# A change to a kernel

A Trainium2 kernel in raw Bass. Each change is traced through the code before it is run; then its result is given, and at the end why.

## The kernel

This version passes the check below.

~~~python
from contextlib import ExitStack
import concourse.bass as bass
import numpy as np
from concourse import mybir
F32 = mybir.dt.float32
BF16 = mybir.dt.bfloat16
F16 = mybir.dt.float16
I32 = mybir.dt.int32
ALU = mybir.AluOpType
ACT = mybir.ActivationFunctionType
AX = mybir.AxisListType
P = 128
B, F, E, U = 2048, 39, 64, 128
D, H1, H2 = 16, 512, 256
TB = 128
NB = 2 * TB
STEPS = B // NB
ROWS = 1000
CH = 8
KP = ROWS // CH
N_ONEHOT = 12
PAIRS = N_ONEHOT // 2
PARTS = 3
J = 3
EG = 22
PITCH = J * EG
KT = J * F
UNITS = EG // 2
ORDER = [(g // 2, g % 2, j) for g in range(EG) for j in range(J) if g + EG * j < E]
QUADS = len(ORDER) // 4
FIRST_OF_UNIT = [min(n for n, o in enumerate(ORDER) if o[0] == u) for u in range(UNITS)] + [E]
SQ = 3
OHR = 3
JOBS = [
    (1, "look", (0, 0)), (1, "look", (0, 1)), (2, "mlp", 0),
    (3, "look", (1, 0)), (3, "look", (1, 1)), (4, "mlp", 1),
    (5, "look", (2, 0)), (5, "look", (2, 1)), (6, "mlp", 2),
    (7, "look", (3, 0)), (7, "look", (3, 1)), (8, "mlp", 3),
    (9, "look", (4, 0)), (9, "look", (4, 1)),
    (10, "look", (5, 0)), (10, "look", (5, 1)),
]
LOOKS = 2 * PAIRS
MLP_READS = [2, 4, 6, 7]
MLPS = MLP_READS[-1]
def build(nc, tables, ids, ids_by_field, dense_t, w_t, w1, b1, w2, b2, w3, out):
    with ExitStack() as ctx:
        def sb(name, shape, dt):
            return ctx.enter_context(nc.sbuf_tensor(name, shape, dt))
        def pb(name, shape, dt):
            return ctx.enter_context(nc.psum_tensor(name, shape, dt))
        def sem(name):
            return ctx.enter_context(nc.semaphore(name))
        x = [sb(f"x{k}", [P, F * PITCH], F32) for k in range(4)]
        x_slots = [t[:, :].rearrange("p (f c) -> p f c", c=PITCH) for t in x]
        idx = [sb(f"idx{k}", [P, F], I32) for k in range(4)]
        idb = sb("idb", [KP, N_ONEHOT, NB], I32)
        idh = [sb(f"idh{k}", [KP, N_ONEHOT, NB], F16) for k in range(2)]
        onehot = [sb(f"onehot{k}", [KP, CH, 2, NB], BF16) for k in range(OHR)]
        shared = sb("shared", [P, max(N_ONEHOT * CH * E, UNITS * 2 * NB)], F32)
        stage = shared[0:KP, 0:N_ONEHOT * CH * E].rearrange("p (f c e) -> p f c e", f=N_ONEHOT, c=CH)
        xt = shared[0:KT, 0:UNITS * 2 * NB].rearrange("p (u g b) -> p u g b", u=UNITS, g=2)
        table = sb("table", [KP, N_ONEHOT, CH, PARTS, E], BF16)
        row_no = sb("row_no", [KP, CH], F32)
        wj = [sb(f"wj{j}", [KT, U], F32) for j in range(J)]
        ident = sb("ident", [P, P], F32)
        ones = sb("ones", [P, P], F32)
        sq = [sb(f"sq{k}", [P, 4 * NB], F32) for k in range(SQ)]
        acc = [sb(f"acc{k}", [P, 4 * NB], F32) for k in range(2)]
        z = [sb(f"z{k}", [P, NB], F32) for k in range(2)]
        dense = sb("dense", [P, B], F32)
        w1z = sb("w1z", [P, H1], F32)
        w1d = sb("w1d", [P, H1], F32)
        w2s = sb("w2s", [P, H1 // P, H2], F32)
        w3s = sb("w3s", [P, H2 // P], F32)
        b1s = sb("b1s", [P, H1 // P], F32)
        b2s = sb("b2s", [P, H2 // P], F32)
        h1 = sb("h1", [P, H1 // P, NB], F32)
        h2 = sb("h2", [P, H2 // P, NB], F32)
        y = [sb(f"y{k}", [1, NB], F32) for k in range(2)]
        delta = [pb(f"delta{k}", [P, 4 * NB], F32) for k in range(2)]
        turned = [pb(f"turned{k}", [P, 2, 2, TB], F32) for k in range(2)]
        side = [pb(f"side{k}", [P, 512], F32) for k in range(2)]
        idx_in = [sem(f"idx_in{k}") for k in range(4)]
        gathered = [sem(f"gathered{k}") for k in range(4)]
        idb_in = sem("idb_in")
        tables_in = [sem(f"tables_in{k}") for k in range(PAIRS)]
        wj_in = sem("wj_in")
        mlp_in = sem("mlp_in")
        stored = [sem(f"stored{k}") for k in range(2)]
        pads_zero = sem("pads_zero")
        ones_set = sem("ones_set")
        wj_zero = sem("wj_zero")
        dense_zero = sem("dense_zero")
        ident_set = sem("ident_set")
        rows_set = sem("rows_set")
        part1 = sem("part1")
        rest1 = sem("rest1")
        part2 = sem("part2")
        split = sem("split")
        cast = sem("cast")
        hot = sem("hot")
        looked = sem("looked")
        filled = sem("filled")
        turned_up = sem("turned_up")
        xt_ready = sem("xt_ready")
        projected = sem("projected")
        squared = sem("squared")
        summed = sem("summed")
        z_ready = sem("z_ready")
        mlp_done = sem("mlp_done")
        mlp_read = sem("mlp_read")
        out_row = out.rearrange("b o -> o b")
        GATHERS = F - N_ONEHOT
        at_units = lambda s: s * UNITS
        at_quads = lambda s: s * QUADS
        at_sums = lambda s: s * (QUADS - 1)
        at_looks = lambda s: (s + 1) * LOOKS
        at_pairs = lambda s: (s + 1) * PAIRS
        at_mlps = lambda s: (s - 1) * 4
        at_reads = lambda s: (s - 1) * MLPS
        def wait(eng, semaphore, value):
            if not isinstance(value, int) or value > 0:
                eng.wait_ge(semaphore, value)
        def supersteps(eng, step, first, last):
            assert (last - first) % 2 == 1
            with eng.Fori(0, (last - first + 1) // 2) as i:
                for k in range(2):
                    step(i * 2 + (first + k), (first + k) % 2)
        with nc.Block() as block:
            @block.sync
            def _(sp):
                def load_idx(s, k):
                    sp.dma_start(idx[k][:, :], ids[bass.ds((s * 2 + k % 2) * TB, TB), :]).then_inc(idx_in[k], 16)
                def load_idb(s):
                    src = ids_by_field[:, bass.ds(s * NB, NB)]
                    sp.dma_start(idb[:, :, :], src.partition_broadcast(KP)).then_inc(idb_in, 16)
                load_idx(0, 0)
                load_idx(0, 1)
                load_idb(0)
                for k in range(PAIRS):
                    for q in (2 * k, 2 * k + 1):
                        sp.dma_start(stage[:, q, :, :], tables[q].rearrange("(p c) e -> p c e", c=CH)).then_inc(tables_in[k], 16)
                load_idx(1, 2)
                load_idx(1, 3)
                sp.wait_ge(cast, 2)
                load_idb(1)
                sp.wait_ge(wj_zero, J)
                for j in range(J):
                    sp.dma_start(wj[j][j:KT:J, :], w_t).then_inc(wj_in, 16)
                sp.dma_start(w1z[:, :], w1[0:P, :]).then_inc(mlp_in, 16)
                sp.wait_ge(dense_zero, 2)
                sp.dma_start(w1d[0:D, :], w1[P:P + D, :]).then_inc(mlp_in, 16)
                sp.dma_start(dense[0:D, :], dense_t).then_inc(mlp_in, 16)
                sp.dma_start(w2s[:, :, :], w2.rearrange("(k p) n -> p k n", p=P)).then_inc(mlp_in, 16)
                with nc.allow_non_contiguous_dma(reason="small vectors, once"):
                    sp.dma_start(w3s[:, :], w3.rearrange("(k p) o -> p (k o)", p=P)).then_inc(mlp_in, 16)
                    sp.dma_start(b1s[:, :], b1.rearrange("(k p) -> p k", p=P)).then_inc(mlp_in, 16)
                    sp.dma_start(b2s[:, :], b2.rearrange("(k p) -> p k", p=P)).then_inc(mlp_in, 16)
                def step(s, p):
                    for k in (2 * p, 2 * p + 1):
                        sp.wait_ge(gathered[k], (s - p) * (8 * GATHERS))
                        load_idx(s, k)
                    sp.wait_ge(cast, s * 2)
                    load_idb(s)
                supersteps(sp, step, 2, STEPS - 1)
                for k in range(2):
                    sp.wait_ge(stored[k], 16 * (STEPS // 2))
            @block.gpsimd
            def _(pool):
                def gather(s, p, first=False):
                    if not first:
                        pool.wait_ge(turned_up, at_units(s - 1))
                    for k in (2 * p, 2 * p + 1):
                        pool.wait_ge(idx_in[k], 16 if first else s * 8 + (16 - 8 * p))
                        if not first:
                            pool.nop(nofuse=True)
                        for f in range(N_ONEHOT, F):
                            pool.indirect_dma_start(
                                x_slots[k][:, f, 0:E], None, tables[f],
                                bass.IndirectOffsetOnAxis(idx[k][:, f:f + 1], 0),
                            ).then_inc(gathered[k], 16)
                pool.iota(row_no[:, :], [[1, CH]], base=0, channel_multiplier=CH,
                          allow_small_or_imprecise_dtypes=True).then_inc(rows_set, 1)
                pool.wait_ge(ones_set, 1)
                pool.affine_select(ident[:, :], ones[:, :], [[-1, P]], ALU.is_equal, 0.0,
                                   base=0, channel_multiplier=1).then_inc(ident_set, 1)
                gather(0, 0, first=True)
                gather(1, 1, first=True)
                supersteps(pool, gather, 2, STEPS - 1)
            @block.tensor
            def _(pe):
                def free_bank(s, n):
                    known = isinstance(s, int)
                    for back in range(3):
                        for m in reversed(range(n if back == 0 else len(JOBS))):
                            kind, what = JOBS[m][1:]
                            there = not known or (s - back >= 1 if kind == "mlp" else -1 <= s - back < STEPS - 1)
                            if m % 2 == n % 2 and there:
                                if kind == "look":
                                    pe.wait_ge(filled, at_looks(s - back) + 2 * what[0] + what[1] + 1)
                                else:
                                    pe.wait_ge(mlp_read, at_reads(s - back) + MLP_READS[what])
                                return
                def look_up(s, n, k, h):
                    free_bank(s, n)
                    if h == 0:
                        pe.wait_ge(hot, at_pairs(s) + k + 1)
                    if isinstance(s, int) and s == -1 and h == 0:
                        pe.wait_ge(split, k + 1)
                    for q in range(2):
                        for c in range(CH):
                            mm = pe.matmul(side[n % 2][:, q * PARTS * E:(q + 1) * PARTS * E],
                                           onehot[k % OHR][:, c, q, h * TB:(h + 1) * TB],
                                           table[:, 2 * k + q, c, :, :].rearrange("p r e -> p (r e)"),
                                           start=c == 0, stop=c == CH - 1)
                    mm.then_inc(looked, 1)
                def mlp(s, n, part, p):
                    if part == 0:
                        pe.wait_ge(z_ready, s)
                    else:
                        pe.wait_ge(mlp_read, at_reads(s) + MLP_READS[part - 1])
                    free_bank(s, n)
                    bank = side[n % 2]
                    if part < 2:
                        for m in range(2):
                            cols = slice((2 * part + m) * P, (2 * part + m + 1) * P)
                            o = bank[:, m * NB:(m + 1) * NB]
                            pe.matmul(o, w1z[:, cols], z[1 - p][:, :], start=True, stop=False)
                            mm = pe.matmul(o, w1d[:, cols], dense[:, bass.ds((s - 1) * NB, NB)],
                                           start=False, stop=True)
                    elif part == 2:
                        for m in range(2):
                            for k in range(H1 // P):
                                mm = pe.matmul(bank[:, m * NB:(m + 1) * NB], w2s[:, k, m * P:(m + 1) * P],
                                               h1[:, k, :], start=k == 0, stop=k == H1 // P - 1)
                    else:
                        for k in range(H2 // P):
                            mm = pe.matmul(bank[0:1, 0:NB], w3s[:, k:k + 1], h2[:, k, :],
                                           start=k == 0, stop=k == H2 // P - 1)
                    mm.then_inc(mlp_done, 1)
                def transpose(s, u, p):
                    if u == 0:
                        for k in (2 * p, 2 * p + 1):
                            pe.wait_ge(gathered[k], (s - p) * (8 * GATHERS) + 16 * GATHERS)
                        pe.wait_ge(filled, at_looks(s))
                    wait(pe, xt_ready, at_units(s) + (u - 1 if u >= 2 else 0))
                    for g in range(2):
                        for h in range(2):
                            e0 = 2 * u + g
                            mm = pe.transpose(turned[u % 2][0:KT, g, h, :], x[2 * p + h][:, e0:e0 + EG * (KT - 1) + 1:EG],
                                              ident[:, :])
                    mm.then_inc(turned_up, 1)
                def project(s, u):
                    pe.wait_ge(xt_ready, at_units(s) + u + 1)
                    for n in range(FIRST_OF_UNIT[u], FIRST_OF_UNIT[u + 1]):
                        _, g, j = ORDER[n]
                        quad = n // 4
                        if n % 4 == 0:
                            wait(pe, squared, at_quads(s) + quad - 1)
                        mm = pe.matmul(delta[quad % 2][:, (n % 4) * NB:(n % 4 + 1) * NB], wj[j][:, :],
                                       xt[:, u, g, :], start=True, stop=True)
                        if n % 4 == 3:
                            mm.then_inc(projected, 1)
                def step(s, p, look=True, run_mlp=True):
                    transpose(s, 0, p)
                    for u in range(UNITS):
                        if u + 1 < UNITS:
                            transpose(s, u + 1, p)
                        project(s, u)
                        for n, (at, kind, what) in enumerate(JOBS):
                            if at == u and kind == "look" and look:
                                look_up(s, n, *what)
                            if at == u and kind == "mlp" and run_mlp:
                                mlp(s, n, what, p)
                pe.wait_ge(pads_zero, 4)
                pe.wait_ge(ident_set, 1)
                for n, (_, kind, what) in enumerate(JOBS):
                    if kind == "look":
                        look_up(-1, n, *what)
                pe.wait_ge(wj_in, 16 * J)
                step(0, 0, run_mlp=False)
                pe.wait_ge(mlp_in, 16 * 7)
                supersteps(pe, step, 1, STEPS - 2)
                step(STEPS - 1, 1, look=False)
                for n, (_, kind, what) in enumerate(JOBS):
                    if kind == "mlp":
                        mlp(STEPS, n, what, 0)
            @block.scalar
            def _(act):
                def cast_ids(s, p, half):
                    cols = slice(0, 4) if half == 0 else slice(4, N_ONEHOT)
                    if half == 0:
                        act.wait_ge(idb_in, s * 16 + 16)
                        wait(act, hot, at_pairs(s - 2))
                    act.activation(idh[p][:, cols, :], idb[:, cols, :], ACT.Copy).then_inc(cast, 1)
                def copy_turned(s, u):
                    act.wait_ge(turned_up, at_units(s) + u + 1)
                    wait(act, projected, at_quads(s - 1) + (FIRST_OF_UNIT[u + 1] - 1) // 4 + 1)
                    act.activation(xt[:, u, :, :], turned[u % 2][0:KT, :, :, :].rearrange("p g h b -> p g (h b)"),
                                   ACT.Copy).then_inc(xt_ready, 1)
                def square(s, quad, p):
                    act.wait_ge(projected, at_quads(s) + quad + 1)
                    if quad == 0:
                        wait(act, z_ready, s - 1)
                        to = acc[p]
                    else:
                        wait(act, summed, at_sums(s) + quad - 1 - (SQ - 1))
                        to = sq[(quad - 1) % SQ]
                    act.activation(to[:, :], delta[quad % 2][:, :], ACT.Square).then_inc(squared, 1)
                def read_mlp(s, n, part, p):
                    act.wait_ge(mlp_done, at_mlps(s) + part + 1)
                    bank = side[n % 2]
                    if part < 3:
                        to, bias = ((h1, b1s), (h1, b1s), (h2, b2s))[part]
                        for m in range(2):
                            k = 2 * part + m if part < 2 else m
                            act.activation(to[:, k, :], bank[:, m * NB:(m + 1) * NB], ACT.Relu,
                                           bias=bias[:, k:k + 1]).then_inc(mlp_read, 1)
                    else:
                        wait(act, stored[1 - p], 8 * (s - 2 + p))
                        act.activation(y[1 - p][:, :], bank[0:1, 0:NB], ACT.Copy).then_inc(mlp_read, 1)
                        act.wait_ge(mlp_read, at_reads(s) + MLPS)
                        act.dma_start(out_row[:, bass.ds((s - 1) * NB, NB)], y[1 - p][:, :]).then_inc(stored[1 - p], 16)
                def step(s, p, look=True, run_mlp=True):
                    copy_turned(s, 0)
                    if look:
                        cast_ids(s + 1, 1 - p, 0)
                    for u in range(UNITS):
                        if u + 1 < UNITS:
                            copy_turned(s, u + 1)
                        if u == 0 and look:
                            cast_ids(s + 1, 1 - p, 1)
                        for quad in range(QUADS):
                            if FIRST_OF_UNIT[u] <= 4 * quad + 3 < FIRST_OF_UNIT[u + 1]:
                                square(s, quad, p)
                        for n, (at, kind, what) in enumerate(JOBS):
                            if at == u and kind == "mlp" and run_mlp:
                                read_mlp(s, n, what, p)
                cast_ids(0, 0, 0)
                cast_ids(0, 0, 1)
                for k in range(PAIRS):
                    pair = slice(2 * k, 2 * k + 2)
                    act.wait_ge(tables_in[k], 32)
                    act.activation(table[:, pair, :, 0, :], stage[:, pair, :, :], ACT.Copy).then_inc(part1, 1)
                    if k:
                        pair = slice(2 * k - 2, 2 * k)
                        act.wait_ge(rest1, k)
                        act.activation(table[:, pair, :, 1, :], stage[:, pair, :, :], ACT.Copy).then_inc(part2, 1)
                act.wait_ge(rest1, PAIRS)
                act.activation(table[:, N_ONEHOT - 2:N_ONEHOT, :, 1, :], stage[:, N_ONEHOT - 2:N_ONEHOT, :, :],
                               ACT.Copy).then_inc(part2, 1)
                step(0, 0, run_mlp=False)
                act.wait_ge(mlp_in, 16 * 7)
                supersteps(act, step, 1, STEPS - 2)
                step(STEPS - 1, 1, look=False)
                for n, (_, kind, what) in enumerate(JOBS):
                    if kind == "mlp":
                        read_mlp(STEPS, n, what, 0)
            @block.vector
            def _(dve):
                def make_hot(s, k, p):
                    dve.wait_ge(cast, (s + 1) * 2 + (1 if 2 * k + 2 <= 4 else 2))
                    wait(dve, looked, at_looks(s) + 2 * (k - OHR) + 2)
                    for c in range(CH):
                        ins = dve.tensor_scalar(onehot[k % OHR][:, c, :, :], idh[p][:, 2 * k:2 * k + 2, :],
                                                row_no[:, c:c + 1], None, ALU.is_equal)
                    ins.then_inc(hot, 1)
                def fill(s, n, k, h, p):
                    dve.wait_ge(looked, at_looks(s) + 2 * k + h + 1)
                    parts = side[n % 2][:, 0:2 * PARTS * E].rearrange("p (q r e) -> p q e r", q=2, r=PARTS)
                    dve.tensor_reduce(x_slots[2 * p + h][:, 2 * k:2 * k + 2, 0:E], parts, AX.X, ALU.add).then_inc(filled, 1)
                def add(s, quad, p):
                    if quad == 0:
                        return
                    dve.wait_ge(squared, at_quads(s) + quad + 1)
                    if quad > 1:
                        dve.wait_ge(summed, at_sums(s) + quad - 1)
                    dve.tensor_tensor(acc[p][:, :], acc[p][:, :], sq[(quad - 1) % SQ][:, :], ALU.add).then_inc(summed, 1)
                    if quad == QUADS - 1:
                        dve.wait_ge(summed, at_sums(s) + quad)
                        dve.tensor_reduce(z[p][:, :], acc[p][:, :].rearrange("p (e b) -> p b e", e=4), AX.X,
                                          ALU.add).then_inc(z_ready, 1)
                def step(s, p, look=True):
                    if look:
                        make_hot(s, 0, 1 - p)
                        make_hot(s, 1, 1 - p)
                    for u in range(UNITS):
                        for quad in range(QUADS):
                            if FIRST_OF_UNIT[u] <= 4 * quad + 3 < FIRST_OF_UNIT[u + 1]:
                                add(s, quad, p)
                        for n, (at, kind, what) in enumerate(JOBS):
                            if at == u and kind == "look" and look:
                                k, h = what
                                fill(s, n, k, h, 1 - p)
                                if h == 1 and k + 2 < PAIRS:
                                    make_hot(s, k + 2, 1 - p)
                dve.memset(ones[:, :], 1.0).then_inc(ones_set, 1)
                for j in range(J):
                    dve.memset(wj[j][:, :], 0.0).then_inc(wj_zero, 1)
                for t in x_slots:
                    dve.memset(t[:, :, E:PITCH], 0.0).then_inc(pads_zero, 1)
                dve.memset(w1d[:, :], 0.0).then_inc(dense_zero, 1)
                dve.memset(dense[:, :], 0.0).then_inc(dense_zero, 1)
                dve.wait_ge(rows_set, 1)
                make_hot(-1, 0, 0)
                make_hot(-1, 1, 0)
                for k in range(PAIRS + 1):
                    if k < PAIRS:
                        pair = slice(2 * k, 2 * k + 2)
                        dve.wait_ge(part1, k + 1)
                        dve.tensor_tensor(stage[:, pair, :, :], stage[:, pair, :, :], table[:, pair, :, 0, :],
                                          ALU.subtract).then_inc(rest1, 1)
                    if k:
                        pair = slice(2 * k - 2, 2 * k)
                        dve.wait_ge(part2, k)
                        dve.tensor_tensor(table[:, pair, :, 2, :], stage[:, pair, :, :], table[:, pair, :, 1, :],
                                          ALU.subtract).then_inc(split, 1)
                for n, (_, kind, what) in enumerate(JOBS):
                    if kind == "look":
                        k, h = what
                        fill(-1, n, k, h, 0)
                        if h == 1 and k + 2 < PAIRS:
                            make_hot(-1, k + 2, 0)
                step(0, 0)
                supersteps(dve, step, 1, STEPS - 2)
                step(STEPS - 1, 1, look=False)
def kernel(**inputs):
    import concourse.bacc as bacc
    from concourse.bass_utils import run_bass_kernel_spmd as run
    nc = bacc.Bacc("TRN2", target_bir_lowering=False, num_devices=1)
    arrays = {}
    def put(name, a):
        a = np.ascontiguousarray(a)
        arrays[name] = a
        return nc.dram_tensor(name, a.shape, mybir.dt.from_np(a.dtype), kind="ExternalInput").ap()
    small = [f for f in range(F) if inputs[f"tbl_{f}"].shape[0] == ROWS][:N_ONEHOT]
    slots = small + [f for f in range(F) if f not in small]
    ids = np.asarray(inputs["ids"])
    tables = [put(f"tbl_{f}", inputs[f"tbl_{f}"]) for f in slots]
    args = [
        put("ids", ids[:, slots]),
        put("ids_by_field", ids[:, small].T),
        put("dense_t", np.asarray(inputs["dense_ctx"]).T),
        put("w_t", np.asarray(inputs["L0_rec_inner_w"])[:, slots].T),
    ]
    args += [put(n, inputs[n]) for n in ("W_top1", "b_top1", "W_top2", "b_top2", "W_top3")]
    out = nc.dram_tensor("out", (B, 1), F32, kind="ExternalOutput").ap()
    build(nc, tables, *args, out)
    r = run(nc, [arrays], core_ids=[0])
    return r.results[0]["out"]
~~~

## The check

Each version is built for the chip and then run in the instruction-level simulator with its race detector on. The run must end, and the outputs must be finite and agree with the reference within bounds. A version can fail by a data race, a semaphore race, a deadlock, NaN or inf, wrong values, a read of memory that it has not written, or a refusal by the build. The simulator fills memory that was never written with NaN and refuses most reads of bytes that still belong to an earlier tile.

## Change 1, to the kernel above

~~~diff
--- before.py
+++ after.py
@@ -5,6 +5,7 @@
 F32 = mybir.dt.float32
 BF16 = mybir.dt.bfloat16
 F16 = mybir.dt.float16
+F32R = mybir.dt.float32r
 I32 = mybir.dt.int32
 ALU = mybir.AluOpType
 ACT = mybir.ActivationFunctionType
@@ -15,11 +16,11 @@
 TB = 128
 NB = 2 * TB
 STEPS = B // NB
-ROWS = 1000
-CH = 8
-KP = ROWS // CH
-N_ONEHOT = 12
-PAIRS = N_ONEHOT // 2
+KP = 125
+PAIR_CH = [8] * 6 + [10]
+PAIRS = len(PAIR_CH)
+N_ONEHOT = 2 * PAIRS
+MAX_CH = max(PAIR_CH)
 PARTS = 3
 J = 3
 EG = 22
@@ -29,16 +30,19 @@
 ORDER = [(g // 2, g % 2, j) for g in range(EG) for j in range(J) if g + EG * j < E]
 QUADS = len(ORDER) // 4
 FIRST_OF_UNIT = [min(n for n, o in enumerate(ORDER) if o[0] == u) for u in range(UNITS)] + [E]
+XR = 4
 SQ = 3
+LAST_IN_RING = lambda n, ring, k: max(m for m in range(n) if m % ring == k)
 OHR = 3
-JOBS = [
-    (1, "look", (0, 0)), (1, "look", (0, 1)), (2, "mlp", 0),
-    (3, "look", (1, 0)), (3, "look", (1, 1)), (4, "mlp", 1),
-    (5, "look", (2, 0)), (5, "look", (2, 1)), (6, "mlp", 2),
-    (7, "look", (3, 0)), (7, "look", (3, 1)), (8, "mlp", 3),
-    (9, "look", (4, 0)), (9, "look", (4, 1)),
-    (10, "look", (5, 0)), (10, "look", (5, 1)),
-]
+STAGES = 4
+PLAN = [(1, 0), (2, 1), (2, "mlp"), (4, 2), (4, "mlp"), (5, 3), (6, "mlp"), (7, 4), (8, "mlp"), (8, 5), (10, 6)]
+JOBS = []
+for _at, _what in PLAN:
+    if _what == "mlp":
+        JOBS.append((_at, "mlp", sum(kind == "mlp" for _, kind, _ in JOBS)))
+    else:
+        JOBS += [(_at, "look", (_what, h)) for h in range(2)]
+assert len(JOBS) % 2 == 0
 LOOKS = 2 * PAIRS
 MLP_READS = [2, 4, 6, 7]
 MLPS = MLP_READS[-1]
@@ -50,33 +54,41 @@
             return ctx.enter_context(nc.psum_tensor(name, shape, dt))
         def sem(name):
             return ctx.enter_context(nc.semaphore(name))
-        x = [sb(f"x{k}", [P, F * PITCH], F32) for k in range(4)]
-        x_slots = [t[:, :].rearrange("p (f c) -> p f c", c=PITCH) for t in x]
+        x_all = sb("x_all", [P, 4, F * PITCH], F32)
+        x = [x_all[:, k, :] for k in range(4)]
+        x_slots = [t.rearrange("p (f c) -> p f c", c=PITCH) for t in x]
+        stage = [x_all[0:KP, 2:4, :].rearrange("p k c -> p (k c)")[:, k * 2 * MAX_CH * E:][:, 0:2 * ch * E]
+                 .rearrange("p (q c e) -> p q c e", q=2, c=ch)
+                 for k, ch in [(n % STAGES, ch) for n, ch in enumerate(PAIR_CH)]]
         idx = [sb(f"idx{k}", [P, F], I32) for k in range(4)]
         idb = sb("idb", [KP, N_ONEHOT, NB], I32)
-        idh = [sb(f"idh{k}", [KP, N_ONEHOT, NB], F16) for k in range(2)]
-        onehot = [sb(f"onehot{k}", [KP, CH, 2, NB], BF16) for k in range(OHR)]
-        shared = sb("shared", [P, max(N_ONEHOT * CH * E, UNITS * 2 * NB)], F32)
-        stage = shared[0:KP, 0:N_ONEHOT * CH * E].rearrange("p (f c e) -> p f c e", f=N_ONEHOT, c=CH)
-        xt = shared[0:KT, 0:UNITS * 2 * NB].rearrange("p (u g b) -> p u g b", u=UNITS, g=2)
-        table = sb("table", [KP, N_ONEHOT, CH, PARTS, E], BF16)
-        row_no = sb("row_no", [KP, CH], F32)
+        idh = sb("idh", [KP, N_ONEHOT, NB], F16)
+        onehot = [sb(f"onehot{k}", [KP, MAX_CH, 2, NB], BF16) for k in range(OHR)]
+        table = [sb(f"table{k}", [KP, 2, ch, PARTS, E], BF16) for k, ch in enumerate(PAIR_CH)]
+        row_no = {ch: sb(f"row_no{ch}", [KP, ch], F32) for ch in sorted(set(PAIR_CH))}
+        xh = sb("xh", [KT, XR, 2, NB], F32R)
+        xl = sb("xl", [KT, XR, 2, NB], F32R)
         wj = [sb(f"wj{j}", [KT, U], F32) for j in range(J)]
+        wjh = [sb(f"wjh{j}", [KT, U], F32R) for j in range(J)]
+        wjl = [sb(f"wjl{j}", [KT, U], F32R) for j in range(J)]
         ident = sb("ident", [P, P], F32)
         ones = sb("ones", [P, P], F32)
         sq = [sb(f"sq{k}", [P, 4 * NB], F32) for k in range(SQ)]
-        acc = [sb(f"acc{k}", [P, 4 * NB], F32) for k in range(2)]
+        acc_all = sb("acc_all", [P, 2, 4 * NB], F32)
+        acc = [acc_all[:, k, :] for k in range(2)]
         z = [sb(f"z{k}", [P, NB], F32) for k in range(2)]
-        dense = sb("dense", [P, B], F32)
+        dense = sb("dense", [P, B], F32R)
+        dense_f = acc_all[0:D, :, :].rearrange("p k c -> p (k c)")
+        y = [sb(f"y{k}", [1, NB], F32) for k in range(2)]
         w1z = sb("w1z", [P, H1], F32)
-        w1d = sb("w1d", [P, H1], F32)
+        w1d = sb("w1d", [P, H1], F32R)
         w2s = sb("w2s", [P, H1 // P, H2], F32)
         w3s = sb("w3s", [P, H2 // P], F32)
         b1s = sb("b1s", [P, H1 // P], F32)
         b2s = sb("b2s", [P, H2 // P], F32)
         h1 = sb("h1", [P, H1 // P, NB], F32)
+        w1d_f = h1[0:D, 0:2, :].rearrange("p k c -> p (k c)")
         h2 = sb("h2", [P, H2 // P, NB], F32)
-        y = [sb(f"y{k}", [1, NB], F32) for k in range(2)]
         delta = [pb(f"delta{k}", [P, 4 * NB], F32) for k in range(2)]
         turned = [pb(f"turned{k}", [P, 2, 2, TB], F32) for k in range(2)]
         side = [pb(f"side{k}", [P, 512], F32) for k in range(2)]
@@ -86,6 +98,7 @@
         tables_in = [sem(f"tables_in{k}") for k in range(PAIRS)]
         wj_in = sem("wj_in")
         mlp_in = sem("mlp_in")
+        rest_in = sem("rest_in")
         stored = [sem(f"stored{k}") for k in range(2)]
         pads_zero = sem("pads_zero")
         ones_set = sem("ones_set")
@@ -102,7 +115,12 @@
         looked = sem("looked")
         filled = sem("filled")
         turned_up = sem("turned_up")
-        xt_ready = sem("xt_ready")
+        xh_ready = sem("xh_ready")
+        xl_ready = sem("xl_ready")
+        dense_high = sem("dense_high")
+        dense_low = sem("dense_low")
+        wj_high = sem("wj_high")
+        wj_low = sem("wj_low")
         projected = sem("projected")
         squared = sem("squared")
         summed = sem("summed")
@@ -137,25 +155,27 @@
                 load_idx(0, 0)
                 load_idx(0, 1)
                 load_idb(0)
-                for k in range(PAIRS):
-                    for q in (2 * k, 2 * k + 1):
-                        sp.dma_start(stage[:, q, :, :], tables[q].rearrange("(p c) e -> p c e", c=CH)).then_inc(tables_in[k], 16)
+                for k, ch in enumerate(PAIR_CH):
+                    if k >= STAGES:
+                        sp.wait_ge(split, k - STAGES + 1)
+                    for q in range(2):
+                        sp.dma_start(stage[k][:, q, :, :], tables[2 * k + q].rearrange("(p c) e -> p c e", c=ch)).then_inc(tables_in[k], 16)
+                    if k == STAGES - 1:
+                        sp.dma_start(dense_f[:, :], dense_t).then_inc(mlp_in, 16)
+                        sp.dma_start(w1d_f[:, :], w1[P:P + D, :]).then_inc(mlp_in, 16)
+                        sp.wait_ge(wj_zero, J)
+                        for j in range(J):
+                            sp.dma_start(wj[j][j:KT:J, :], w_t).then_inc(wj_in, 16)
                 load_idx(1, 2)
                 load_idx(1, 3)
                 sp.wait_ge(cast, 2)
                 load_idb(1)
-                sp.wait_ge(wj_zero, J)
-                for j in range(J):
-                    sp.dma_start(wj[j][j:KT:J, :], w_t).then_inc(wj_in, 16)
-                sp.dma_start(w1z[:, :], w1[0:P, :]).then_inc(mlp_in, 16)
-                sp.wait_ge(dense_zero, 2)
-                sp.dma_start(w1d[0:D, :], w1[P:P + D, :]).then_inc(mlp_in, 16)
-                sp.dma_start(dense[0:D, :], dense_t).then_inc(mlp_in, 16)
-                sp.dma_start(w2s[:, :, :], w2.rearrange("(k p) n -> p k n", p=P)).then_inc(mlp_in, 16)
+                sp.dma_start(w1z[:, :], w1[0:P, :]).then_inc(rest_in, 16)
+                sp.dma_start(w2s[:, :, :], w2.rearrange("(k p) n -> p k n", p=P)).then_inc(rest_in, 16)
                 with nc.allow_non_contiguous_dma(reason="small vectors, once"):
-                    sp.dma_start(w3s[:, :], w3.rearrange("(k p) o -> p (k o)", p=P)).then_inc(mlp_in, 16)
-                    sp.dma_start(b1s[:, :], b1.rearrange("(k p) -> p k", p=P)).then_inc(mlp_in, 16)
-                    sp.dma_start(b2s[:, :], b2.rearrange("(k p) -> p k", p=P)).then_inc(mlp_in, 16)
+                    sp.dma_start(w3s[:, :], w3.rearrange("(k p) o -> p (k o)", p=P)).then_inc(rest_in, 16)
+                    sp.dma_start(b1s[:, :], b1.rearrange("(k p) -> p k", p=P)).then_inc(stored[0], 16)
+                    sp.dma_start(b2s[:, :], b2.rearrange("(k p) -> p k", p=P)).then_inc(stored[1], 16)
                 def step(s, p):
                     for k in (2 * p, 2 * p + 1):
                         sp.wait_ge(gathered[k], (s - p) * (8 * GATHERS))
@@ -164,7 +184,7 @@
                     load_idb(s)
                 supersteps(sp, step, 2, STEPS - 1)
                 for k in range(2):
-                    sp.wait_ge(stored[k], 16 * (STEPS // 2))
+                    sp.wait_ge(stored[k], 16 + 16 * (STEPS // 2))
             @block.gpsimd
             def _(pool):
                 def gather(s, p, first=False):
@@ -179,12 +199,14 @@
                                 x_slots[k][:, f, 0:E], None, tables[f],
                                 bass.IndirectOffsetOnAxis(idx[k][:, f:f + 1], 0),
                             ).then_inc(gathered[k], 16)
-                pool.iota(row_no[:, :], [[1, CH]], base=0, channel_multiplier=CH,
-                          allow_small_or_imprecise_dtypes=True).then_inc(rows_set, 1)
+                for ch, rows in row_no.items():
+                    pool.iota(rows[:, :], [[1, ch]], base=0, channel_multiplier=ch,
+                              allow_small_or_imprecise_dtypes=True).then_inc(rows_set, 1)
                 pool.wait_ge(ones_set, 1)
                 pool.affine_select(ident[:, :], ones[:, :], [[-1, P]], ALU.is_equal, 0.0,
                                    base=0, channel_multiplier=1).then_inc(ident_set, 1)
                 gather(0, 0, first=True)
+                pool.wait_ge(split, PAIRS)
                 gather(1, 1, first=True)
                 supersteps(pool, gather, 2, STEPS - 1)
             @block.tensor
@@ -208,11 +230,11 @@
                     if isinstance(s, int) and s == -1 and h == 0:
                         pe.wait_ge(split, k + 1)
                     for q in range(2):
-                        for c in range(CH):
+                        for c in range(PAIR_CH[k]):
                             mm = pe.matmul(side[n % 2][:, q * PARTS * E:(q + 1) * PARTS * E],
                                            onehot[k % OHR][:, c, q, h * TB:(h + 1) * TB],
-                                           table[:, 2 * k + q, c, :, :].rearrange("p r e -> p (r e)"),
-                                           start=c == 0, stop=c == CH - 1)
+                                           table[k][:, q, c, :, :].rearrange("p r e -> p (r e)"),
+                                           start=c == 0, stop=c == PAIR_CH[k] - 1)
                     mm.then_inc(looked, 1)
                 def mlp(s, n, part, p):
                     if part == 0:
@@ -243,7 +265,7 @@
                         for k in (2 * p, 2 * p + 1):
                             pe.wait_ge(gathered[k], (s - p) * (8 * GATHERS) + 16 * GATHERS)
                         pe.wait_ge(filled, at_looks(s))
-                    wait(pe, xt_ready, at_units(s) + (u - 1 if u >= 2 else 0))
+                    wait(pe, xl_ready, at_units(s) + (u - 1 if u >= 2 else 0))
                     for g in range(2):
                         for h in range(2):
                             e0 = 2 * u + g
@@ -251,14 +273,16 @@
                                               ident[:, :])
                     mm.then_inc(turned_up, 1)
                 def project(s, u):
-                    pe.wait_ge(xt_ready, at_units(s) + u + 1)
+                    pe.wait_ge(xl_ready, at_units(s) + u + 1)
                     for n in range(FIRST_OF_UNIT[u], FIRST_OF_UNIT[u + 1]):
                         _, g, j = ORDER[n]
                         quad = n // 4
                         if n % 4 == 0:
                             wait(pe, squared, at_quads(s) + quad - 1)
-                        mm = pe.matmul(delta[quad % 2][:, (n % 4) * NB:(n % 4 + 1) * NB], wj[j][:, :],
-                                       xt[:, u, g, :], start=True, stop=True)
+                        o = delta[quad % 2][:, (n % 4) * NB:(n % 4 + 1) * NB]
+                        pe.matmul(o, wjh[j][:, :], xh[:, u % XR, g, :], start=True, stop=False)
+                        pe.matmul(o, wjh[j][:, :], xl[:, u % XR, g, :], start=False, stop=False)
+                        mm = pe.matmul(o, wjl[j][:, :], xh[:, u % XR, g, :], start=False, stop=True)
                         if n % 4 == 3:
                             mm.then_inc(projected, 1)
                 def step(s, p, look=True, run_mlp=True):
@@ -272,14 +296,15 @@
                                 look_up(s, n, *what)
                             if at == u and kind == "mlp" and run_mlp:
                                 mlp(s, n, what, p)
-                pe.wait_ge(pads_zero, 4)
                 pe.wait_ge(ident_set, 1)
                 for n, (_, kind, what) in enumerate(JOBS):
                     if kind == "look":
                         look_up(-1, n, *what)
-                pe.wait_ge(wj_in, 16 * J)
+                pe.wait_ge(pads_zero, 4)
+                pe.wait_ge(wj_low, J)
                 step(0, 0, run_mlp=False)
-                pe.wait_ge(mlp_in, 16 * 7)
+                pe.wait_ge(dense_low, 4)
+                pe.wait_ge(rest_in, 16 * 3)
                 supersteps(pe, step, 1, STEPS - 2)
                 step(STEPS - 1, 1, look=False)
                 for n, (_, kind, what) in enumerate(JOBS):
@@ -287,21 +312,23 @@
                         mlp(STEPS, n, what, 0)
             @block.scalar
             def _(act):
-                def cast_ids(s, p, half):
+                def cast_ids(s, half):
                     cols = slice(0, 4) if half == 0 else slice(4, N_ONEHOT)
                     if half == 0:
                         act.wait_ge(idb_in, s * 16 + 16)
-                        wait(act, hot, at_pairs(s - 2))
-                    act.activation(idh[p][:, cols, :], idb[:, cols, :], ACT.Copy).then_inc(cast, 1)
-                def copy_turned(s, u):
+                        wait(act, hot, at_pairs(s - 1))
+                    act.activation(idh[:, cols, :], idb[:, cols, :], ACT.Copy).then_inc(cast, 1)
+                def free_xr(s, u):
+                    last = u - XR if u >= XR else LAST_IN_RING(UNITS, XR, u % XR)
+                    wait(act, projected, at_quads(s if u >= XR else s - 1) + (FIRST_OF_UNIT[last + 1] - 1) // 4 + 1)
+                def high_half(s, u):
                     act.wait_ge(turned_up, at_units(s) + u + 1)
-                    wait(act, projected, at_quads(s - 1) + (FIRST_OF_UNIT[u + 1] - 1) // 4 + 1)
-                    act.activation(xt[:, u, :, :], turned[u % 2][0:KT, :, :, :].rearrange("p g h b -> p g (h b)"),
-                                   ACT.Copy).then_inc(xt_ready, 1)
+                    free_xr(s, u)
+                    act.activation(xh[:, u % XR, :, :], turned[u % 2][0:KT, :, :, :].rearrange("p g h b -> p g (h b)"),
+                                   ACT.Copy).then_inc(xh_ready, 1)
                 def square(s, quad, p):
                     act.wait_ge(projected, at_quads(s) + quad + 1)
                     if quad == 0:
-                        wait(act, z_ready, s - 1)
                         to = acc[p]
                     else:
                         wait(act, summed, at_sums(s) + quad - 1 - (SQ - 1))
@@ -317,40 +344,47 @@
                             act.activation(to[:, k, :], bank[:, m * NB:(m + 1) * NB], ACT.Relu,
                                            bias=bias[:, k:k + 1]).then_inc(mlp_read, 1)
                     else:
-                        wait(act, stored[1 - p], 8 * (s - 2 + p))
+                        act.wait_ge(stored[1 - p], s * 8 + 8 * p)
                         act.activation(y[1 - p][:, :], bank[0:1, 0:NB], ACT.Copy).then_inc(mlp_read, 1)
                         act.wait_ge(mlp_read, at_reads(s) + MLPS)
                         act.dma_start(out_row[:, bass.ds((s - 1) * NB, NB)], y[1 - p][:, :]).then_inc(stored[1 - p], 16)
                 def step(s, p, look=True, run_mlp=True):
-                    copy_turned(s, 0)
+                    high_half(s, 0)
                     if look:
-                        cast_ids(s + 1, 1 - p, 0)
+                        cast_ids(s + 1, 0)
                     for u in range(UNITS):
                         if u + 1 < UNITS:
-                            copy_turned(s, u + 1)
+                            high_half(s, u + 1)
                         if u == 0 and look:
-                            cast_ids(s + 1, 1 - p, 1)
+                            cast_ids(s + 1, 1)
                         for quad in range(QUADS):
                             if FIRST_OF_UNIT[u] <= 4 * quad + 3 < FIRST_OF_UNIT[u + 1]:
                                 square(s, quad, p)
                         for n, (at, kind, what) in enumerate(JOBS):
                             if at == u and kind == "mlp" and run_mlp:
                                 read_mlp(s, n, what, p)
-                cast_ids(0, 0, 0)
-                cast_ids(0, 0, 1)
-                for k in range(PAIRS):
-                    pair = slice(2 * k, 2 * k + 2)
-                    act.wait_ge(tables_in[k], 32)
-                    act.activation(table[:, pair, :, 0, :], stage[:, pair, :, :], ACT.Copy).then_inc(part1, 1)
+                cast_ids(0, 0)
+                cast_ids(0, 1)
+                for k in range(PAIRS + 1):
+                    if k < PAIRS:
+                        act.wait_ge(tables_in[k], 32)
+                        act.activation(table[k][:, :, :, 0, :], stage[k], ACT.Copy).then_inc(part1, 1)
                     if k:
-                        pair = slice(2 * k - 2, 2 * k)
                         act.wait_ge(rest1, k)
-                        act.activation(table[:, pair, :, 1, :], stage[:, pair, :, :], ACT.Copy).then_inc(part2, 1)
-                act.wait_ge(rest1, PAIRS)
-                act.activation(table[:, N_ONEHOT - 2:N_ONEHOT, :, 1, :], stage[:, N_ONEHOT - 2:N_ONEHOT, :, :],
-                               ACT.Copy).then_inc(part2, 1)
+                        act.activation(table[k - 1][:, :, :, 1, :], stage[k - 1], ACT.Copy).then_inc(part2, 1)
+                    if k == STAGES - 1:
+                        act.wait_ge(wj_in, 16 * J)
+                        for j in range(J):
+                            act.activation(wjh[j][:, :], wj[j][:, :], ACT.Copy).then_inc(wj_high, 1)
+                        act.wait_ge(mlp_in, 32)
+                        act.wait_ge(dense_zero, 2)
+                        act.activation(dense[0:D, :], dense_f[:, :], ACT.Copy).then_inc(dense_high, 1)
+                        act.activation(dense[64:64 + D, :], dense_f[:, :], ACT.Copy).then_inc(dense_high, 1)
+                        act.activation(w1d[0:D, :], w1d_f[:, :], ACT.Copy).then_inc(dense_high, 1)
+                        act.activation(w1d[32:32 + D, :], w1d_f[:, :], ACT.Copy).then_inc(dense_high, 1)
                 step(0, 0, run_mlp=False)
-                act.wait_ge(mlp_in, 16 * 7)
+                for k in range(2):
+                    act.wait_ge(stored[k], 16)
                 supersteps(act, step, 1, STEPS - 2)
                 step(STEPS - 1, 1, look=False)
                 for n, (_, kind, what) in enumerate(JOBS):
@@ -358,13 +392,21 @@
                         read_mlp(STEPS, n, what, 0)
             @block.vector
             def _(dve):
-                def make_hot(s, k, p):
+                def make_hot(s, k):
                     dve.wait_ge(cast, (s + 1) * 2 + (1 if 2 * k + 2 <= 4 else 2))
-                    wait(dve, looked, at_looks(s) + 2 * (k - OHR) + 2)
-                    for c in range(CH):
-                        ins = dve.tensor_scalar(onehot[k % OHR][:, c, :, :], idh[p][:, 2 * k:2 * k + 2, :],
-                                                row_no[:, c:c + 1], None, ALU.is_equal)
+                    if k >= OHR:
+                        dve.wait_ge(looked, at_looks(s) + 2 * (k - OHR) + 2)
+                    elif not (isinstance(s, int) and s == -1):
+                        dve.wait_ge(looked, at_looks(s - 1) + 2 * LAST_IN_RING(PAIRS, OHR, k) + 2)
+                    ch = PAIR_CH[k]
+                    for c in range(ch):
+                        ins = dve.tensor_scalar(onehot[k % OHR][:, c, :, :], idh[:, 2 * k:2 * k + 2, :],
+                                                row_no[ch][:, c:c + 1], None, ALU.is_equal)
                     ins.then_inc(hot, 1)
+                def low_half(s, u):
+                    dve.wait_ge(xh_ready, at_units(s) + u + 1)
+                    dve.tensor_tensor(xl[:, u % XR, :, :], turned[u % 2][0:KT, :, :, :].rearrange("p g h b -> p g (h b)"),
+                                      xh[:, u % XR, :, :].bitcast(F32), ALU.subtract).then_inc(xl_ready, 1)
                 def fill(s, n, k, h, p):
                     dve.wait_ge(looked, at_looks(s) + 2 * k + h + 1)
                     parts = side[n % 2][:, 0:2 * PARTS * E].rearrange("p (q r e) -> p q e r", q=2, r=PARTS)
@@ -382,9 +424,13 @@
                                           ALU.add).then_inc(z_ready, 1)
                 def step(s, p, look=True):
                     if look:
-                        make_hot(s, 0, 1 - p)
-                        make_hot(s, 1, 1 - p)
+                        make_hot(s, 0)
+                    low_half(s, 0)
+                    if look:
+                        make_hot(s, 1)
                     for u in range(UNITS):
+                        if u + 1 < UNITS:
+                            low_half(s, u + 1)
                         for quad in range(QUADS):
                             if FIRST_OF_UNIT[u] <= 4 * quad + 3 < FIRST_OF_UNIT[u + 1]:
                                 add(s, quad, p)
@@ -393,34 +439,42 @@
                                 k, h = what
                                 fill(s, n, k, h, 1 - p)
                                 if h == 1 and k + 2 < PAIRS:
-                                    make_hot(s, k + 2, 1 - p)
+                                    make_hot(s, k + 2)
                 dve.memset(ones[:, :], 1.0).then_inc(ones_set, 1)
                 for j in range(J):
                     dve.memset(wj[j][:, :], 0.0).then_inc(wj_zero, 1)
-                for t in x_slots:
+                for t in x_slots[0:2]:
                     dve.memset(t[:, :, E:PITCH], 0.0).then_inc(pads_zero, 1)
-                dve.memset(w1d[:, :], 0.0).then_inc(dense_zero, 1)
-                dve.memset(dense[:, :], 0.0).then_inc(dense_zero, 1)
-                dve.wait_ge(rows_set, 1)
-                make_hot(-1, 0, 0)
-                make_hot(-1, 1, 0)
+                dve.memset(w1d[:, :].bitcast(F32), 0.0).then_inc(dense_zero, 1)
+                dve.memset(dense[:, :].bitcast(F32), 0.0).then_inc(dense_zero, 1)
+                dve.wait_ge(rows_set, len(row_no))
+                make_hot(-1, 0)
+                make_hot(-1, 1)
                 for k in range(PAIRS + 1):
                     if k < PAIRS:
-                        pair = slice(2 * k, 2 * k + 2)
                         dve.wait_ge(part1, k + 1)
-                        dve.tensor_tensor(stage[:, pair, :, :], stage[:, pair, :, :], table[:, pair, :, 0, :],
-                                          ALU.subtract).then_inc(rest1, 1)
+                        dve.tensor_tensor(stage[k], stage[k], table[k][:, :, :, 0, :], ALU.subtract).then_inc(rest1, 1)
                     if k:
-                        pair = slice(2 * k - 2, 2 * k)
                         dve.wait_ge(part2, k)
-                        dve.tensor_tensor(table[:, pair, :, 2, :], stage[:, pair, :, :], table[:, pair, :, 1, :],
+                        dve.tensor_tensor(table[k - 1][:, :, :, 2, :], stage[k - 1], table[k - 1][:, :, :, 1, :],
                                           ALU.subtract).then_inc(split, 1)
+                dve.wait_ge(split, PAIRS)
+                for t in x_slots[2:4]:
+                    dve.memset(t[:, :, E:PITCH], 0.0).then_inc(pads_zero, 1)
+                dve.wait_ge(wj_high, J)
+                for j in range(J):
+                    dve.tensor_tensor(wjl[j][:, :], wj[j][:, :], wjh[j][:, :].bitcast(F32), ALU.subtract).then_inc(wj_low, 1)
                 for n, (_, kind, what) in enumerate(JOBS):
                     if kind == "look":
                         k, h = what
                         fill(-1, n, k, h, 0)
                         if h == 1 and k + 2 < PAIRS:
-                            make_hot(-1, k + 2, 0)
+                            make_hot(-1, k + 2)
+                dve.wait_ge(dense_high, 4)
+                for to in (dense[32:32 + D, :], dense[96:96 + D, :]):
+                    dve.tensor_tensor(to, dense_f[:, :], dense[0:D, :].bitcast(F32), ALU.subtract).then_inc(dense_low, 1)
+                for to in (w1d[64:64 + D, :], w1d[96:96 + D, :]):
+                    dve.tensor_tensor(to, w1d_f[:, :], w1d[0:D, :].bitcast(F32), ALU.subtract).then_inc(dense_low, 1)
                 step(0, 0)
                 supersteps(dve, step, 1, STEPS - 2)
                 step(STEPS - 1, 1, look=False)
@@ -433,7 +487,9 @@
         a = np.ascontiguousarray(a)
         arrays[name] = a
         return nc.dram_tensor(name, a.shape, mybir.dt.from_np(a.dtype), kind="ExternalInput").ap()
-    small = [f for f in range(F) if inputs[f"tbl_{f}"].shape[0] == ROWS][:N_ONEHOT]
+    small = []
+    for ch in PAIR_CH:
+        small += [f for f in range(F) if inputs[f"tbl_{f}"].shape[0] == KP * ch and f not in small][:2]
     slots = small + [f for f in range(F) if f not in small]
     ids = np.asarray(inputs["ids"])
     tables = [put(f"tbl_{f}", inputs[f"tbl_{f}"]) for f in slots]
~~~

### Trace

1. The diff, in order.
- `F32R` is added. The constants become `PAIR_CH` (six 8s and a 10), `PAIRS`=7, `N_ONEHOT`=14, `XR`=4 and `STAGES`=4. `JOBS` is rebuilt from `PLAN`.
- Buffers: `x_all` holds x slots 0..3. `stage` lies in slots 2..3, and `idh` is single. `table` becomes a list and `row_no` a dict. `xh`/`xl` rings replace `xt`, and `wjh`/`wjl` are new. `dense_f` aliases `acc_all`, `w1d_f` aliases `h1`, and `dense`/`w1d` become F32R.
- Semaphores: `rest_in`, `xh_ready`, `xl_ready`, `dense_high/low` and `wj_high/low` are new. `stored` also counts b1 and b2.
- SP: staged table loads wait on `split`, and the small loads move. Pool: two iotas, and `wait_ge(split, PAIRS)` before gather 1.
- PE: three matmuls per projection, with waits on `xl_ready`, `wj_low`, `dense_low` and `rest_in`.
- ACT: `free_xr`, `high_half` and splits. The `z_ready` wait goes.
- DVE: `low_half`, a new hot ring wait, later pads, and low parts. Host: `small` is chosen per `ch`.

2. Space, in bytes per partition: x 41184, idx 624, idb 14336, idh 7168, onehot 30720, table 36864+7680, row_no 72, xh+xl 16384, nine wj 4608, ident+ones 1024, sq 12288, acc 8192, z 2048, dense 8192, y 2048, w1z+w1d 4096, w2s 4096, small 32, h1 4096, h2 2048. The sum is 207800 against about 212,800. It fits even with some padding. PSUM is 4+2+2=8 banks, as before.

3. Does `stage` stay in slots 2..3? They hold 2*2574=5148 floats. Entry 3 starts at 3840 and an entry spans at most 1280, ending at 5120. Pair 4 reuses entry 0 after `split`≥1, and pair 6 reuses entry 2 after `split`≥3. `split` k follows part1, rest1 and part2 of that pair, so all readers are finished. Gather 1 waits for `split` 7. The slot 2..3 pad memsets follow `dve.wait_ge(split, PAIRS)`. Fills of fields 0..13 and gathers of 14..38 are disjoint.

4. Can the prologue lock? SP at k=3 needs only `wj_zero` 3, from early memsets. ACT at k=3 needs `wj_in` 48 and `mlp_in` 32, both issued before SP first waits on `split`, and `dense_zero` 2, set before the first `make_hot`. ACT then goes on to pairs 4..6, whose loads need `split` 1..3, already reachable. DVE waits `wj_high`, then fills, and PE look-ups need `split` and `hot`. PE waits `pads_zero` 4 only after its look-ups. Those pads precede the fills on DVE, so no cycle forms.

5. `JOBS`, by index: look0 0-1, look1 2-3, mlp0 4, look2 5-6, mlp1 7, look3 8-9, mlp2 10, look4 11-12, mlp3 13, look5 14-15, look6 16-17. That is 18 jobs, so parity carries over steps. `free_bank` for n=6 waits mlp0's read, n=9 mlp1, n=12 mlp2, n=15 mlp3. In step 0 the mlp entries are skipped, so n=6 falls to n=2. In step 7, n=4 finds look6 h0 of step 6: 98+13=111 of 112 fills. In step 8, n=4 finds n=10 of step 7. All are reachable.

6. Onehot ring and single `idh`. `LAST_IN_RING(7,3,0)`=6, so `make_hot(0,0)` waits `looked` 14; slots 1 and 2 wait 10 and 12. For k=3 the wait is the look of k=0. `cast_ids(s+1)` waits `hot` 7(s+1), which covers every reader of the previous ids (7 at s=0, 49 at s=6). Hots 2..6 are made in DVE units 1,2,4,5,7 and used in PE units 4,5,7,8,10, so there is no cycle. `load_idb(s)` waits 2s casts. Ids to 1249 are exact in fp16.

7. xh/xl ring. Units 0..9 have 6 entries and unit 10 has 4. `free_xr(s,4)` needs quad (6-1)//4=1, count 2, completed at n=7 in unit 1. PE reaches project(1) with `xl_ready` 2, while ACT reaches `high_half(4)` in its unit 3. For u=0,1,2,3 the old units are 8,9,10,7, giving counts 14,15,16,12 of the prior step; at s=0 all are at most 0 and skipped. DVE writes `xl` after `xh_ready`, so it inherits that wait. `turned` is reused when `xl_ready` reaches 11s+u-1 for u≥1, and 11s for u=0. DVE reads it after ACT is done, so those two reads never share a bank at once.

8. Could the PE, ACT, DVE loop stall? `low_half(s,u+1)` needs `high_half(u+1)`, which needs `transpose(u+1)`, issued after PE's unit u-1 jobs. Those need fills and hots from DVE units up to u-1, and mlp reads from ACT units up to u-1. At unit 8, look5 h1 waits mlp3's read, which ACT issues after squares whose projections PE has already issued. Closed.

9. Projection accumulates in one delta region: start on the first, then two without start, before another group opens in the bank. By the Trainium skill's PSUM page, start clears the whole bank's bits but not its data, so the finished neighbour survives. Products hh, h·l and l·h are present.

10. Removed `z_ready` wait: is `acc[p]` still free? PE's mlp(s-1) waited `z_ready` s-1 before any `projected` of step s, so square(s,0) for s≥2 is ordered. For s=0, `projected` 1 depends on `xl_ready` 1, which DVE raises after its `dense_low` reads in its FIFO. The skill's hazard of unsynchronised same-engine read-after-write does not apply: these are reads before a foreign write. `h1` is overwritten only after `mlp_done`, behind `dense_low` 4.

11. The split dense product: dense rows 0/32/64/96 hold h,l,h,l and w1d rows hold h,h,l,l. All four products arise once, and other rows are zero. The DVE inputs `dense_f` and `dense[0:D]` both start at partition 0, so the quadrant hang is not met.

12. Counts. `rest_in` has three DMAs, 48. `stored` starts at 16 each: s=1 waits 16, s=3 waits 32, s=8 waits 64 (16 and three stores). The end is 80 for both. ACT waits 16 on each before the first biased read. `rows_set` waits 2.

13. Legality of F32R: ACT and DVE write F32R outputs, and both matmul operands are F32R. Zero rows of `dense` and `w1d` come from memsets through `.bitcast(F32)`. The Trainium skill does not say whether a builder checks such producers, so this stays open. The host needs two tables of 1250 rows; the reference's sizes are not printed.

14. Weighing: no unordered access, count mismatch or cycle emerged. The riskiest new access is `dense_f` inside `acc_all` against square(0,0), closed by `pe.wait_ge(xl_ready, at_units(s) + u + 1)`. The residual risk is a build refusal around F32R. The forecast is a pass.

Verdict before the run: it passes the check (chance of passing: 80 in 100).

### Result

The version passed the check.

## Why change 1 passed

A near version failed with a data race:

~~~text
RaceCondition: Single-core race (core 0)
READ(b1s) without proper synchronization with prior op WRITE(b1s) that updates stored0 to 16, but this READ only waited on stored0 >= 0. The prior op is SDMA packets on HWDGE queue of SP (qSPDynamicHW) engines 0,1,2,3,4,5,6,7,8,9,10,11,12,13,14,15 (#28 on engine 0).
Prior Instruction I-85 :  SP DMACopy out=[dt.float32@b1s_set:[[4, 128], [1, 4], [1, 1]]] in=[dt.float32@b_top1_set:[[1, 128], [128, 4], [1, 1]]] queue=qSPDynamicHW mode=Copy oob_is_err=True cce_op=AluOpType.bypass single_packet=False ant_dge_precooked=True  update:S[stored0]+=16
[cut]
~~~

From that version to this one:

~~~diff
--- before.py
+++ after.py
@@ -384,5 +384,6 @@
                         act.activation(w1d[32:32 + D, :], w1d_f[:, :], ACT.Copy).then_inc(dense_high, 1)
                 step(0, 0, run_mlp=False)
-                act.wait_ge(rest_in, 16 * 3)
+                for k in range(2):
+                    act.wait_ge(stored[k], 16)
                 supersteps(act, step, 1, STEPS - 2)
                 step(STEPS - 1, 1, look=False)
~~~

The weakest spot is the arrival of `b1s` and `b2s`. The change takes their loads off the common load count and lets them raise `stored[0]` and `stored[1]`. `rest_in` then counts three DMAs (`w1z`, `w2s`, `w3s`), so `rest_in` at 48 says nothing about either bias.

ACT first reads `b1s` in `read_mlp` part 0 of step 1. Its own wait on `stored[1 - p]` comes only in part 3. The line that keeps this right is `act.wait_ge(stored[k], 16)`, run for both k before `supersteps(act, step, 1, STEPS - 2)`. No output store comes before it, so 16 can only be the bias load.

The near version had `act.wait_ge(rest_in, 16 * 3)` there. Its message names READ(b1s) against the SP write that "updates stored0 to 16", with the reader having "only waited on stored0 >= 0". `b2s` is exposed in the same way through `stored[1]`; the cut message does not name it.

The message asks for `stored0` at 16, and the Trainium skill's DMA page agrees: of a DMA's count only the full 16 shows that its data landed, and completion is not FIFO per issuing engine.

On a chip. No chip run of this version is shown, and a pass in the simulator leaves that open.

The trace in hindsight. The forecast was right. Step 12 decided it: "ACT waits 16 on each before the first biased read", with `rest_in` at 48 and `stored` ending at 16 + 16 * 4 = 80.

The recount gives 207800 bytes, ring counts 14, 15, 16 and 12, and hot waits 14, 10 and 12.

Step 10 argues s≥2 and s=0 for `acc[p]` and leaves s=1 unsaid; the s=0 chain also precedes square(1,0). Step 13 rested on unprinted matter, the builder's F32R checks and the table sizes. The pass settles that the build accepts the F32R producers and that the host's table choice works for these inputs.

To carry over. When a change moves some DMAs to another semaphore, list each engine's first read of each loaded buffer and check that it follows a wait, its own or that of an engine it has waited for, on the semaphore which that very DMA raises, before later increments can meet the same count.
